# Merging the three per-stage blocks of the macaron kernel (FFN, attention, FFN) into a single block, with semaphore waits in place of the stage barriers

A Trainium2 kernel in raw Bass, reviewed for correctness before it was run.

## The reference

~~~python
import numpy as np
import jax
import jax.numpy as jnp
def _softmax(x, axis=-1):
    return jax.nn.softmax(x, axis=axis)
def _gelu(x):
    return jax.nn.gelu(x, approximate=True)
def _silu(x):
    return jax.nn.silu(x)
def _sigmoid(x):
    return jax.nn.sigmoid(x)
def _layernorm(x, axis=-1, eps=1e-05):
    m = jnp.mean(x, axis=axis, keepdims=True)
    v = jnp.var(x, axis=axis, keepdims=True)
    return (x - m) / jnp.sqrt(v + eps)
def _scatter_add(tgt, idx, src, axis=0):
    return tgt.at[idx].add(src)
def _segment_sum(src, seg, n):
    return jax.ops.segment_sum(src, seg, n)
kernel_name = 'mk_macaron_d1_jaxref_r8_032874'
def setup_inputs(seed: int=0):
    np.random.seed(seed)
    _w = jnp.asarray
    def _L0_attn_setup():
        import jax, jax.numpy as jnp
        import numpy as np
        BATCH, SEQ, D_MODEL, N_HEADS, D_HEAD = (2, 256, 256, 16, 128)
        ATTN_SCALE = np.sqrt(D_HEAD).astype(np.float32)
        IGNORE = jnp.float32(-100000.0)
        key = jax.random.key(seed)
        ks = jax.random.split(key, 5)
        init = 1.0 / np.sqrt(D_MODEL)
        return {'x': jax.random.normal(ks[0], (BATCH, SEQ, D_MODEL), jnp.float32), 'W_Q': jax.random.normal(ks[1], (N_HEADS, D_MODEL, D_HEAD), jnp.float32) * init, 'W_K': jax.random.normal(ks[2], (N_HEADS, D_MODEL, D_HEAD), jnp.float32) * init, 'W_V': jax.random.normal(ks[3], (N_HEADS, D_MODEL, D_HEAD), jnp.float32) * init, 'W_O': jax.random.normal(ks[4], (N_HEADS, D_HEAD, D_MODEL), jnp.float32) * init, 'b_Q': jnp.zeros((N_HEADS, D_HEAD), jnp.float32), 'b_K': jnp.zeros((N_HEADS, D_HEAD), jnp.float32), 'b_V': jnp.zeros((N_HEADS, D_HEAD), jnp.float32), 'b_O': jnp.zeros((D_MODEL,), jnp.float32)}
    _L0_attn_in = _L0_attn_setup()
    def _L0_ffn_setup():
        import jax, jax.numpy as jnp
        import numpy as np
        H = 256
        E = 8
        TOP_K = 2
        I_MOE = 176
        I_SH = 704
        BS, NT = (2, 64)
        key = jax.random.key(seed)
        ks = jax.random.split(key, 7)
        s = lambda d: (1.0 / np.sqrt(d)).astype(np.float32)
        return {'hidden_states': jax.random.normal(ks[0], (BS, NT, H), jnp.float32), 'gate_w': jax.random.normal(ks[1], (E, H), jnp.float32) * s(H), 'w1': jax.random.normal(ks[2], (E, 2 * I_MOE, H), jnp.float32) * s(H), 'w2': jax.random.normal(ks[3], (E, H, I_MOE), jnp.float32) * s(I_MOE), 'shared_gate_up_w': jax.random.normal(ks[4], (2 * I_SH, H), jnp.float32) * s(H), 'shared_down_w': jax.random.normal(ks[5], (H, I_SH), jnp.float32) * s(I_SH), 'shared_gate_w': jax.random.normal(ks[6], (1, H), jnp.float32) * s(H)}
    _L0_ffn_in = _L0_ffn_setup()
    _d = {'L0_attn_x': _L0_attn_in['x'], 'L0_attn_W_Q': _L0_attn_in['W_Q'], 'L0_attn_W_K': _L0_attn_in['W_K'], 'L0_attn_W_V': _L0_attn_in['W_V'], 'L0_attn_W_O': _L0_attn_in['W_O'], 'L0_attn_b_Q': _L0_attn_in['b_Q'], 'L0_attn_b_K': _L0_attn_in['b_K'], 'L0_attn_b_V': _L0_attn_in['b_V'], 'L0_attn_b_O': _L0_attn_in['b_O'], 'L0_ffn_gate_w': _L0_ffn_in['gate_w'], 'L0_ffn_w1': _L0_ffn_in['w1'], 'L0_ffn_w2': _L0_ffn_in['w2'], 'L0_ffn_shared_gate_up_w': _L0_ffn_in['shared_gate_up_w'], 'L0_ffn_shared_down_w': _L0_ffn_in['shared_down_w'], 'L0_ffn_shared_gate_w': _L0_ffn_in['shared_gate_w']}
    _x0 = _d['L0_attn_x']
    _d['L0_attn_x'] = jax.random.normal(jax.random.fold_in(jax.random.key(seed), 1), (4, 256, 256), dtype=_x0.dtype)
    del _x0
    return _d
def reference(L0_attn_x, L0_attn_W_Q, L0_attn_W_K, L0_attn_W_V, L0_attn_W_O, L0_attn_b_Q, L0_attn_b_K, L0_attn_b_V, L0_attn_b_O, L0_ffn_gate_w, L0_ffn_w1, L0_ffn_w2, L0_ffn_shared_gate_up_w, L0_ffn_shared_down_w, L0_ffn_shared_gate_w):
    def _L0_attn_ref(x, W_Q, W_K, W_V, W_O, b_Q, b_K, b_V, b_O):
        import jax, jax.numpy as jnp
        import numpy as np
        BATCH, SEQ, D_MODEL, N_HEADS, D_HEAD = (2, 256, 256, 16, 128)
        ATTN_SCALE = np.sqrt(D_HEAD).astype(np.float32)
        IGNORE = jnp.float32(-100000.0)
        q = jnp.einsum('bpd,hde->bphe', x, W_Q) + b_Q
        k = jnp.einsum('bpd,hde->bphe', x, W_K) + b_K
        v = jnp.einsum('bpd,hde->bphe', x, W_V) + b_V
        scores = jnp.einsum('bqhe,bkhe->bhqk', q, k) / ATTN_SCALE
        S = x.shape[1]
        causal = jnp.tril(jnp.ones((S, S), bool))
        scores = jnp.where(causal, scores, IGNORE)
        attn = jax.nn.softmax(scores, axis=-1)
        z = jnp.einsum('bkhe,bhqk->bqhe', v, attn)
        out = jnp.einsum('bqhe,hed->bqd', z, W_O) + b_O
        return out
    def _L0_ffn_ref(hidden_states, gate_w, w1, w2, shared_gate_up_w, shared_down_w, shared_gate_w):
        import jax, jax.numpy as jnp
        import numpy as np
        H = 256
        E = 8
        TOP_K = 2
        I_MOE = 176
        I_SH = 704
        BS, NT = (2, 64)
        bs, nt, h = hidden_states.shape
        x = hidden_states.reshape(-1, h)
        T = x.shape[0]
        gu = x @ shared_gate_up_w.T
        g, u = jnp.split(gu, 2, axis=-1)
        shared = jax.nn.silu(g) * u @ shared_down_w.T
        shared = jax.nn.sigmoid(x @ shared_gate_w.T) * shared
        logits = x @ gate_w.T
        probs = jax.nn.softmax(logits.astype(jnp.float32), axis=-1)
        top_w, top_i = jax.lax.top_k(probs, TOP_K)
        top_w = top_w / jnp.sum(top_w, axis=-1, keepdims=True)
        combine = jnp.zeros((T, E), top_w.dtype).at[jnp.arange(T)[:, None], top_i].set(top_w)
        gu_e = jnp.einsum('th,eih->tei', x, w1)
        ge, ue = jnp.split(gu_e, 2, axis=-1)
        he = jax.nn.silu(ge) * ue
        ye = jnp.einsum('tei,ehi->teh', he, w2)
        out = jnp.einsum('teh,te->th', ye, combine.astype(x.dtype)) + shared
        return out.reshape(bs, nt, h)
    x = L0_attn_x
    x = x + 0.5 * _L0_ffn_ref(_layernorm(x, axis=-1), L0_ffn_gate_w, L0_ffn_w1, L0_ffn_w2, L0_ffn_shared_gate_up_w, L0_ffn_shared_down_w, L0_ffn_shared_gate_w)
    x = x + _L0_attn_ref(_layernorm(x, axis=-1), L0_attn_W_Q, L0_attn_W_K, L0_attn_W_V, L0_attn_W_O, L0_attn_b_Q, L0_attn_b_K, L0_attn_b_V, L0_attn_b_O)
    x = x + 0.5 * _L0_ffn_ref(_layernorm(x, axis=-1), L0_ffn_gate_w, L0_ffn_w1, L0_ffn_w2, L0_ffn_shared_gate_up_w, L0_ffn_shared_down_w, L0_ffn_shared_gate_w)
    return x
_drawn_inputs = setup_inputs
def setup_inputs(seed=0):
    import zlib
    import numpy as np
    out = dict(_drawn_inputs(seed))
    spreads = {'L0_attn_b_Q': (0.0, 0.1),
     'L0_attn_b_K': (0.0, 0.1),
     'L0_attn_b_V': (0.0, 0.1),
     'L0_attn_b_O': (0.0, 0.1)}
    factors = {}
    for name, (base, spread) in spreads.items():
        noise = np.random.default_rng([zlib.crc32(name.encode()), seed]).standard_normal(out[name].shape)
        drawn = base * np.exp(spread * noise) if base else spread * noise
        out[name] = jnp.asarray(drawn.astype(out[name].dtype))
    for name, factor in factors.items():
        out[name] = (out[name] * factor).astype(out[name].dtype)
    return out
~~~

## The kernel before

This version passed the check below.

Parts that the change does not touch are left out, as marked.

~~~python
import numpy as np
import concourse.bass as bass
from concourse import mybir
from contextlib import ExitStack
FP32 = mybir.dt.float32
FP32R = mybir.dt.float32r
BF16 = mybir.dt.bfloat16
I32 = mybir.dt.int32
ALU = mybir.AluOpType
ACT = mybir.ActivationFunctionType
AX = mybir.AxisListType
P = 128
BATCH, SEQ, D = 4, 256, 256
TOK = BATCH * SEQ
NT = TOK // P
KD = D // P
HALF = 512
NE = 8
TOP_K = 2
IM = 176
IC = IM // 2
ISH = 704
SC = -(-ISH // P)
LASTW = ISH - (SC - 1) * P
assert 2 * LASTW == P
CH = 2 * KD * P
WGU = 2 * KD * ISH
STW = 3 * D
NG = NE + 1
NH, DH = 16, 128
NP = NH // 2
NM = TOP_K * NT + NE - 1
VOID = -(-NM // NT) * NT
AHEAD = 4
WARM = (24, 4, 8)
STEPS = 6
OUT_LAG = 9
XR = 6
YR = 6
NST = 4
NIN = 8
EPS = 1e-5
IGNORE = -100000.0
BIG = 3.0e38
INV_SCALE = 1.0 / float(np.sqrt(np.float32(DH)))
POOL_FIRST = {"normed": (2, 3, 5, 6, 7), "assigned": (9, 10, 11), "hot": (12, 13), "gather1": (18,),
              "gather2": (19,), "gather3": (20, 21, 22)}
POOL_SECOND = {"normed": (0, 1, 2), "assigned": (3,), "hot": (4, 5)}
LOWS_FIRST = {"stats1": (1,), "mul0": (4,), "mul6": (8,), "mul7": (14, 15), "mul8": (16,), "out3": (17,)}
LOWS_SECOND = {"mul7": (6, 7)}
HIGHS_FIRST = {"turn0": (1, 2), "logits0": (3, 4, 5), "silu0": (6, 7, 8), "turn1": (9,), "silu2": (10,),
               "logits1": (11, 12), "silu3": (13, 14, 15), "silu5": (16, 17), "high5": (18,), "silu6": (19,),
               "silu7": (20, 21, 22)}
HIGHS_SECOND = {"turn1": (0, 1), "logits1": (2, 3), "silu3": (4, 5), "silu5": (6, 7)}
XN_OUT_FIRST, XN_OUT_SECOND = (9, 12), (1, 3)
R1 = 8
C_ID = 0
C_DESC = C_ID + P
C_M128 = C_DESC + NE
C_LT = C_M128 + NT
C_MI = C_LT + NE * NE
C_MP = C_MI + NM
C_P = C_MP + NM
C_J = C_P + 1
C_VOID = C_J + TOP_K * NT
C_ZERO = C_VOID + NM
C_U = C_ZERO + 1
C_ONE = C_U + P
C_COL = C_ONE + P
C_MASK = C_COL + P
C_N = C_MASK + 3 * P
# ... lines 72 to 92 left out
def macaron(nc, x_in, consts, wgate, wgu, wd, w1, w2, wqkv, wo, bqkv, bo, out):
    ctx = ExitStack()
    with ctx:
        def sbuf(name, shape, dt=FP32, stack=ctx):
            return stack.enter_context(nc.sbuf_tensor(name, shape, dt))
        def sem(name):
            return ctx.enter_context(nc.semaphore(name))
        xd = nc.dram_tensor("x_normed", (TOK, D), FP32, kind="Internal").ap()
        yd = nc.dram_tensor("y_by_token", (VOID * P + TOP_K * TOK, D), FP32, kind="Internal").ap()
        HT = NT // 2
# ... lines 103 to 119 left out
        rstd = sbuf("rstd", [P, NT])
        power = sbuf("power", [P, 2, HT])
        bank = [ctx.enter_context(nc.psum_tensor(f"bank{b}", [P, HALF], FP32)) for b in range(8)]
        ident = cst[:, C_ID:C_ID + P]
        Y_BUF = (2, 3, 0, 1, 4, 5, 2, 3)
        s_y = [sem(f"s_y{b}") for b in range(6)]
        y_in = [0] * 6
        s_xe = [sem(f"s_xe{b}") for b in range(XR)]
        s_yst = [sem(f"s_yst{b}") for b in range(YR)]
        s_in = [sem(f"s_in{b}") for b in range(NIN)]
        in_uses = [0] * NIN
        QKV = 3 * KD * 2 * DH
        area = sbuf("area", [P, NST * STW])
        assert QKV + 2 * D <= NST * STW and QKV + 2 * TOK + 2 * D <= 2 * NE * D
        w_raw, wo_raw = area[:, 0:QKV], area[:, QKV:QKV + 2 * D]
        bias_all = sbuf("bias_all", [P, 3, NH])
        s_b = sem("a_bias")
        s_wraw = sem("a_wraw")
        s_woraw = sem("a_woraw")
        s_qh = sem("a_wh")
        s_ql = sem("a_wl")
        def attn_w(t, kind):
            if kind == "w":
                return t[:, 0:QKV].rearrange("p (t k e) -> p t k e", t=3, k=KD)
            if kind == "z":
                return t[:, QKV:QKV + 2 * TOK].rearrange("p (h n) -> p h n", h=2)
            return t[:, QKV + 2 * TOK:QKV + 2 * TOK + 2 * D].rearrange("p (h n) -> p h n", h=2)
        def split_matmuls(pe, psum, lhs, rhs, first, last):
            pe.matmul(psum, lhs[0], rhs[0], start=first, stop=False)
            pe.matmul(psum, lhs[0], rhs[1], start=False, stop=False)
# ... lines 150 to 190 left out
        def norm_low(dve, s, half, banks):
            cols = slice(half * HALF, (half + 1) * HALF)
            for k in range(KD):
                dve.wait_ge(s["xth"], KD * half + k + 1)
                dve.tensor_tensor(xT_l[:, k, cols], bank[banks[k]][:, :], xT_h[:, k, cols].bitcast(FP32),
                                  ALU.subtract).then_inc(s["xtl"], 1)
        def norm_wait(pe, s, half):
            pe.wait_ge(s["xth"], KD * (half + 1))
            pe.wait_ge(s["xtl"], KD * (half + 1))
        norm1, norm2, norm3 = norm_sems("norm1"), norm_sems("norm2"), norm_sems("norm3")
        def ffn(tag, first, n, after):
            loc = ExitStack()
            with loc:
                def sb(name, shape, dt=FP32):
                    return sbuf(f"{name}_{tag}", shape, dt, loc)
                w2_h = area_h[0:IC, :].rearrange("p (e c d) -> p e c d", e=NE, c=2)
                w2_l = area_l[0:IC, :].rearrange("p (e c d) -> p e c d", e=NE, c=2)
                w2_r = area_r[0:IC, :].rearrange("p (e c d) -> p e c d", e=NE, c=2)
# ... lines 209 to 275 left out
                s_up = sem(f"s_up_{tag}")
                s_silu = sem(f"s_silu_{tag}")
                s_hm = sem(f"s_hm_{tag}")
                s_hh = sem(f"s_hh_{tag}")
                s_hl = sem(f"s_hl_{tag}")
                s_dn = sem(f"s_dn_{tag}")
                s_dnv = sem(f"s_dnv_{tag}")
                s_tx = sem(f"s_tx_{tag}")
                s_txh = sem(f"s_txh_{tag}")
                s_txl = sem(f"s_txl_{tag}")
                s_eu = sem(f"s_eu_{tag}")
                s_es = sem(f"s_es_{tag}")
                s_em = sem(f"s_em_{tag}")
                s_th = sem(f"s_th_{tag}")
                s_thh = sem(f"s_thh_{tag}")
                s_thl = sem(f"s_thl_{tag}")
                s_ed = sem(f"s_ed_{tag}")
                s_ye = sem(f"s_ye_{tag}")
                s_add = sem(f"s_add_{tag}")
                s_out = None if first else sem("s_out")
                def ring_uses(m, depth):
                    return (0 if first else -(-(NM - m % depth) // depth)) + m // depth
                jobs = []
                if first:
                    for c in range(SC - 1):
                        cols = slice(c * CH, (c + 1) * CH if c < SC - 2 else WGU)
# ... lines 302 to 318 left out
                def wait_low(eng, q):
                    if lows(q, False):
                        eng.wait_ge(s_wl, lows(q, False))
                    if lows(q, True):
                        eng.wait_ge(s_wlp, lows(q, True))
                def flat(ap):
                    return ap.rearrange("p a b -> p (a b)") if len(ap.shape) == 3 else ap
                def job_high(act, q):
                    _, raw, high, _ = jobs[q]
                    act.wait_ge(s_in[q % NIN], 16 * (in_uses[q % NIN] + q // NIN + 1))
                    act.activation(flat(high), flat(raw), ACT.Copy).then_inc(s_wh, 1)
                def job_low(eng, q, done):
# ... lines 331 to 349 left out
                def attention_low(pool, t):
                    pool.wait_ge(s_qh, 2 * (t + 1))
                    cols = slice(t * (QKV // 3), (t + 1) * (QKV // 3))
                    ins = pool.tensor_tensor(area_l[:, cols], w_raw[:, cols], area_h[:, cols].bitcast(FP32),
                                             ALU.subtract)
                    if t >= 1:
                        ins.then_inc(s_ql, 1)
                block_ctx = ExitStack()
                block = block_ctx.enter_context(nc.Block())
                @block.sync
                def _(sp):
                    if first:
                        def load_x(j):
                            sp.dma_start(x_res[:, j:j + 2, :], x_in[:, j:j + 2, :]).then_inc(s_x[j // 2], 16)
                        load_x(0)
                        load_x(2)
                        sp.dma_start(cst[:, 0:C_DESC], consts[:, 0:C_DESC]).then_inc(s_cst, 16)
                        sp.dma_start(wg_raw, wgate).then_inc(s_gate_in, 16)
                    for q, (src, raw, _, _) in enumerate(jobs):
                        if q >= NIN:
                            sp.wait_ge(s_wh, q - NIN + 1)
                        sp.dma_start(flat(raw), flat(src)).then_inc(s_in[q % NIN], 16)
                        if first and q == 0:
                            for j in range(HT, NT, 2):
                                load_x(j)
                            sp.dma_start(cst[:, C_DESC:C_N], consts[:, C_DESC:C_N]).then_inc(s_cst2, 16)
                        if q in xn_out:
                            j = xn_out.index(q) * HT
                            sp.wait_ge(n["xn"], j + HT)
                            sp.dma_start(xd.rearrange("(j p) d -> p j d", p=P)[:, j:j + HT, :],
                                         xn[:, j:j + HT, :]).then_inc(s_xd, 16)
                    if after:
                        sp.dma_start(w_raw, wqkv[0]).then_inc(s_wraw, 16)
                        sp.dma_start(bias_all[:, :, :], bqkv).then_inc(s_b, 16)
                        sp.dma_start(wo_raw, wo[0]).then_inc(s_woraw, 16)
                    for b in range(YR):
                        sp.wait_ge(s_yst[b], 16 * ring_uses(b + (NM - 1 - b) // YR * YR, YR) + 16)
                    for j in range(NT):
                        if Y_BUF[j] in Y_BUF[:j]:
                            sp.wait_ge(s_add, pair_added(Y_BUF.index(Y_BUF[j])))
                        sp.dma_start(y_buf(j), yd[VOID * P:, :].rearrange("(t j p) d -> j p t d", t=TOP_K, p=P)[j]
                                     ).then_inc(s_y[Y_BUF[j]], 16)
                    if not first:
                        for j in range(NT):
                            sp.wait_ge(s_add, pair_added(j))
                            sp.wait_ge(s_dnv, j + 1)
                            sp.dma_start(out[:, j, :], x_res[:, j, :]).then_inc(s_out, 16)
                        sp.wait_ge(s_out, 16 * NT)
                @block.gpsimd
                def _(pool):
                    def lows_of(place):
                        for q in lows_pool.get(place, ()):
                            job_low(pool, q, s_wlp)
                    if first:
                        pool.wait_ge(s_power, 2)
                        norm_rstd(pool, n, 0)
# ... lines 406 to 420 left out
                    def scatter(m):
                        pool.wait_ge(s_ye, m + 1)
                        pool.indirect_dma_start(
                            yd, bass.IndirectOffsetOnAxis(ap=place[:, m:m + 1], axis=0),
                            ye[m % YR], None).then_inc(s_yst[m % YR], 16)
                    for m in range(NM + OUT_LAG):
                        if m < NM:
                            gather(m)
                            lows_of(f"gather{m}")
                        if m >= OUT_LAG:
                            scatter(m - OUT_LAG)
                    if after:
                        for t in range(3):
                            attention_low(pool, t)
                        norm_rstd(pool, after, 0)
                @block.scalar
                def _(act):
                    def highs(place):
                        for q in highs_at.get(place, ()):
                            job_high(act, q)
                    if first:
                        act.wait_ge(s_gate_in, 16)
                        act.activation(flat(wg_h[:, :, :]), wg_raw, ACT.Copy).then_inc(s_gh, 1)
# ... lines 444 to 531 left out
                            attention_high(act, t)
                    for c in range(SC + AHEAD, 2 * SC):
                        shared_silu(c)
                        shared_high(c)
                    if after:
                        norm_high(act, after, 0, (4, 5))
                @block.vector
                def _(dve):
                    steps = [0]
                    def link(ins):
                        steps[0] += 1
                        ins.then_inc(s_route, 1)
                        dve.wait_ge(s_route, steps[0])
                    def wide(ap):
# ... lines 546 to 574 left out
                    def shared_out(j):
                        dve.wait_ge(s_dn, j + 1)
                        dve.scalar_tensor_tensor(x_res[:, j, :], bank[6 + j % 2][:, 0:D], gates_r[:, 1, j:j + 1],
                                                 x_res[:, j, :], ALU.mult, ALU.add).then_inc(s_dnv, 1)
                    def slots():
                        dve.wait_ge(s_rank, 1)
# ... lines 581 to 601 left out
                        dve.wait_ge(s_slot, 1)
                        dve.tensor_scalar(slot_tile[:, :], slot_i[:, :], -P, None, ALU.bitwise_and).then_inc(s_slot, 1)
                        dve.tensor_scalar(slot_row[:, :], slot_i[:, :], P - 1, None, ALU.bitwise_and).then_inc(s_slot, 1)
                    def tiles_of_slots():
                        copies = [P, TOP_K * NT, NM]
# ... lines 607 to 669 left out
                        norm_aggr(dve, n, 1)
                        lows_of("stats1")
                        dve.wait_ge(s_cst2, 16)
                        dve.tensor_copy(rank_w[:, :, :].rearrange("p a b -> p (a b)"),
                                        cst[:, C_U:C_ONE + P]).then_inc(s_rw, 1)
                    else:
                        norm_stats(dve, n, 1)
                    dve.memset(assigned[:, NT, :], 0.0).then_inc(s_rw, 1)
                    norm_apply(dve, n, 1)
                    shared_mul(0)
                    lows_of("mul0")
                    shared_mul(1)
                    shared_low(0)
# ... lines 683 to 739 left out
                    def add(h):
                        a, t = divmod(h, TOP_K)
                        for j in (2 * a, 2 * a + 1):
                            if t == 0:
                                dve.wait_ge(s_y[Y_BUF[j]], y_count(j))
                            else:
                                dve.wait_ge(s_add, pair_added(j) - 4 + j % 2 + 1)
                            w = gates_r[:, 0, j:j + 1] if t == 0 else cw2[:, j:j + 1]
                            dve.scalar_tensor_tensor(x_res[:, j, :], y_buf(j)[:, t, :], w, x_res[:, j, :],
                                                     ALU.mult, ALU.add).then_inc(s_add, 1)
                    dve.wait_ge(s_dnv, NT // 2)
                    for c in range(SC + AHEAD, 2 * SC):
                        shared_mul(c)
                        shared_low(c)
                    for a in range(2):
                        for h in range(TOP_K * a, TOP_K * (a + 1)):
                            add(h)
                        if after:
                            dve.wait_ge(s_add, 2 * TOP_K * (a + 1))
                            for j in (2 * a, 2 * a + 1):
                                norm_stat(dve, after, j)
# ... lines 761 to 763 left out
                    if after:
                        norm_aggr(dve, after, 0)
                    dve.wait_ge(s_dnv, NT // 2 + 2)
                    for h in range(NT // 2, NT // 2 + TOP_K):
                        add(h)
# ... lines 769 to 771 left out
                        add(h)
                    if after:
                        norm_low(dve, after, 0, (4, 5))
                    dve.wait_ge(s_add, TOP_K * NT)
                    for j in (NT - 2, NT - 1):
                        shared_out(j)
                @block.tensor
                def _(pe):
                    if first:
                        pe.wait_ge(s_zero, 1)
                        some = token_hot[:, :, :, :].rearrange("p a b c -> p (a b c)")
                        for _ in range(WARM[0]):
                            pe.matmul(bank[7][:, :], some[:, 0:P], some[:, 0:HALF], start=True, stop=True)
                        pe.wait_ge(s_cst, 16)
                        norm_turn(pe, n, 0, (0, 1))
                        for _ in range(WARM[1]):
                            pe.matmul(bank[7][:, :], some[:, 0:P], some[:, 0:HALF], start=True, stop=True)
                        norm_wait(pe, n, 0)
                        pe.wait_ge(s_gh, 1)
                        pe.wait_ge(s_gl, 1)
                    def logits(half):
                        if half:
                            pe.wait_ge(s_lgt_sb, 2)
                        toks = slice(half * HALF, (half + 1) * HALF)
                        for k in range(KD):
                            last = split_matmuls(pe, bank[6][:, :], (wg_h[:, k, :], wg_l[:, k, :]),
                                                 (xT_h[:, k, toks], xT_l[:, k, toks]), k == 0, k == KD - 1)
                        last.then_inc(s_lgt, 1)
                    def shared_up(c, between=None):
                        half, ch = divmod(c, SC)
                        if first and c < SC - 1:
                            pe.wait_ge(s_wh, c + 1)
                            wait_low(pe, c)
                        toks = slice(half * HALF, (half + 1) * HALF)
                        for g in range(2 if ch < SC - 1 else 1):
                            if g and between:
                                between()
                            if c >= 2 and g == 0 and (c - 2) % SC < SC - 1:
                                pe.wait_ge(s_silu, c - 1)
                            elif c >= 2:
                                pe.wait_ge(s_hl, c - 1)
                            for k in range(KD):
                                at = ch * CH + (g * KD + k) * P
                                last = split_matmuls(pe, bank[2 * (c % 2) + g][:, :],
# ... lines 816 to 818 left out
                    def shared_down(half, pair):
                        j0 = 4 * half + 2 * pair
                        for cs in (range(SC - 1), range(SC - 1, SC)):
                            for j in (j0, j0 + 1):
                                if pair and cs[0] == 0:
                                    pe.wait_ge(s_dnv, j - 1)
                                toks = slice((j % 4) * P, (j % 4 + 1) * P)
                                for c in cs:
# ... lines 827 to 843 left out
                    def ranks():
                        pe.wait_ge(s_rw, 2 if first else 1)
                        pe.wait_ge(s_assigned, 1)
                        pe.matmul(bank[5][:, 0:(NT + 1) * NE], rank_w[:, 0, :],
# ... lines 848 to 870 left out
                    shared_up(2)
                    norm_wait(pe, n, 1)
                    logits(1)
                    shared_up(3, route_turn)
# ... lines 875 to 903 left out
                    def inner_turn(m, b):
# ... lines 905 to 908 left out
                        last.then_inc(s_th, 1)
                    def down(m, b, guard=True, more=True):
                        e = expert(e_down)
                        pe.wait_ge(s_thh, m + 1)
# ... lines 913 to 922 left out
                        last.then_inc(s_ed, 1)
                    def step(m, r, b, guard=True, q=0):
                        tile_in(r + 1, 1 - b, q)
                        up(m, b)
# ... lines 927 to 948 left out
                    wait_low(pe, len(jobs) - 1)
                    pe.wait_ge(s_dnv, NT // 2)
                    step(2, 2, 0, False)
                    step(3, 3, 1, False)
# ... lines 953 to 967 left out
                    pe.wait_ge(s_ye, NM)
                    for pair in range(2):
                        shared_down(1, pair)
                    if after:
                        keep_warm(pe, 1, WARM[2])
                        norm_turn(pe, after, 0, (4, 5))
                block_ctx.close()
                for b in Y_BUF:
                    y_in[b] += 1
                for q in range(len(jobs)):
                    in_uses[q % NIN] += 1
        def attention():
            loc = ExitStack()
            with loc:
                def sb(name, shape, dt=FP32):
                    return sbuf(f"{name}_a", shape, dt, loc)
                w_h, zT_h, wo_h = [attn_w(area_h, kind) for kind in "wzo"]
                w_l, zT_l, wo_l = [attn_w(area_l, kind) for kind in "wzo"]
# ... lines 986 to 989 left out
                NS = 5
# ... lines 991 to 994 left out
                pT = [sb(f"pT{b}", [P, 3 * P]) for b in range(2)]
                n = norm2
                s_bo = sem("a_bo")
                s_bp = sem("a_bias_pair")
                s_woh = sem("a_woh")
                s_wol = sem("a_wol")
                s_proj = sem("a_proj")
                s_pa = sem("a_proj_act")
                s_pv = sem("a_proj_dve")
                s_sc = sem("a_scores")
                s_sm = sem("a_masked")
                s_mn = sem("a_min")
                s_e = sem("a_exp")
                s_rr = sem("a_recip")
                s_p = sem("a_probs")
                s_pt = sem("a_pT_psum")
                s_ptv = sem("a_pT")
                s_z = sem("a_z_psum")
                s_zh = sem("a_zh")
                s_zl = sem("a_zl")
                s_o = sem("a_o_psum")
                s_ov = sem("a_o_added")
                U = 2 * BATCH
                PROJ = 12
                ORDER = ("A0 A1 A3 A2 O3 V0 S0 S1 B0 S2 V1 T0 S3 V2 B3 T1 M0 B1 B2 T2 M1 S4 T3 M2 S5 S6 "
                         "V3 M3 S7 T4 O0 T5 M4 M5 T6 O1 M6 T7 O2 M7").split()
                ACT_ORDER = ("A0 A2 V0 E0 B0 E1 T0 V2 E2 E3 T1 Z0 B2 T2 Z1 T3 E4 Z2 E5 Z3 E6 T4 T5 E7 Z4 T6 "
                             "Z5 T7 Z6 Z7").split()
                DVE_ORDER = ("A1 A3 O3 K0 K1 R0 R1 V1 K2 K3 B3 R2 B1 L0 R3 K4 L1 K5 R4 K6 R5 K7 L2 R6 L3 V3 "
                             "O0 R7 L4 L5 O1 L6 O2 L7").split()
                POOL_ORDER = "w4 w5 P0 P1 W0 P2 w0 P3 w1 w2 w3 P4 P5 P6 P7".split()
                BANKED = [item for item in ORDER if item[0] in "ABVO"]
                BANK = {item: at % 2 for at, item in enumerate(BANKED)}
                ON_ACT = [item for item in ACT_ORDER if item[0] in "ABV"]
                ON_DVE = [item for item in DVE_ORDER if item[0] in "ABV"]
                PROJECTED = [item for item in ORDER if item[0] in "ABV"]
                ZB = (2, 7)
                def unit(u):
                    return u // 2, u % 2
                block_ctx = ExitStack()
                block = block_ctx.enter_context(nc.Block())
                @block.sync
                def _(sp):
                    sp.dma_start(bo_sb[:, :], bo.partition_broadcast(P)).then_inc(s_bo, 16)
                    with sp.Fori(1, NP) as i:
                        sp.wait_ge(s_ql, 2 * i)
                        sp.dma_start(w_raw, wqkv[i]).then_inc(s_wraw, 16)
                        sp.wait_ge(s_wol, i)
                        sp.dma_start(wo_raw, wo[i]).then_inc(s_woraw, 16)
                PIECE = QKV // 6
                USERS = ("A0 A1 B0 B1".split(), "A2 A3 B2 B3".split(), "V0 V1 V2 V3".split())
                zero = cst[:, C_ZERO:C_ZERO + 1]
                @block.gpsimd
                def _(pool):
                    def w_flat(t):
                        return t[:, :, :, :].rearrange("p a b c -> p (a b c)")
                    def o_flat(t):
                        return t[:, :, :].rearrange("p a b -> p (a b)")
                    def split_qkv(i, c):
                        if c == 0:
                            pool.wait_ge(s_wraw, 16 * (i + 1))
                        last_use = max(PROJECTED.index(item) for item in USERS[c // 2]) + 1
                        pool.wait_ge(s_proj, PROJ * (i - 1) + last_use)
                        cols = slice(c * PIECE, (c + 1) * PIECE)
                        pool.tensor_tensor(w_flat(w_h)[:, cols], w_raw[:, cols], zero.to_broadcast([P, PIECE]),
# ... lines 1060 to 1073 left out
                    def split_out(i, more):
                        pool.wait_ge(s_woraw, 16 * (i + 1))
                        if more != "first":
                            pool.wait_ge(s_o, BATCH * i)
                        pool.tensor_tensor(o_flat(wo_h), wo_raw, zero.to_broadcast([P, 2 * D]),
                                           ALU.add).then_inc(s_woh, 1)
# ... lines 1080 to 1108 left out
                def proj_out(item):
                    kind, x = item[0], int(item[1])
                    if kind == "V":
                        return v[:, 2 * x:2 * x + 2, :].rearrange("p a b -> p (a b)")
                    half = "AB".index(kind)
                    return qk[:, x // 2, x % 2, half * HALF:(half + 1) * HALF]
                @block.scalar
                def _(act):
                    def proj(i, item):
                        act.wait_ge(s_proj, PROJ * i + PROJECTED.index(item) + 1)
                        src = bank[BANK[item]][:, :]
                        x = int(item[1])
                        if item[0] == "V":
                            act.activation(proj_out(item), src, ACT.Copy).then_inc(s_pa, 1)
# ... lines 1123 to 1147 left out
                    body(0, ACT_ORDER[:2])
                    norm_high(act, n, 1, (5, 6))
                    body(0, ACT_ORDER[2:])
                    with act.Fori(1, NP) as i:
                        body(i, ACT_ORDER)
                    norm_high(act, norm3, 0, (3, 4))
                @block.vector
                def _(dve):
                    norm_stats(dve, n, 1)
                    dve.wait_ge(s_b, 16)
                    dve.tensor_copy(bias[:, :, :], bias_all[:, :, 0:2]).then_inc(s_bp, 1)
                    def proj(i, item):
                        dve.wait_ge(s_proj, PROJ * i + PROJECTED.index(item) + 1)
                        src = bank[BANK[item]][:, :]
                        x = int(item[1])
# ... lines 1163 to 1188 left out
                    def added(i, bt):
                        dve.wait_ge(s_o, BATCH * i + bt + 1)
                        r = x_res[:, 2 * bt:2 * bt + 2, :].rearrange("p a b -> p (a b)")
                        dve.tensor_tensor(r, r, bank[BANK[f"O{bt}"]][:, :], ALU.add).then_inc(s_ov, 1)
                    def body(i, fresh=False, last=False):
                        dve.wait_ge(s_bp, i + 1)
                        for item in DVE_ORDER:
# ... lines 1196 to 1198 left out
                            if fresh and item == "O0":
                                dve.wait_ge(s_bo, 16 + BATCH)
                            if last and item == "L6":
                                dve.wait_ge(s_ov, BATCH * i + 2)
                                norm_stats(dve, norm3, 0)
                            if last and item == "O2":
# ... lines 1205 to 1218 left out
                    next_bias(0)
                    with dve.Fori(1, NP - 1) as i:
                        body(i)
                        next_bias(i)
                    body(NP - 1, last=True)
                    norm_low(dve, norm3, 0, (3, 4))
                    added(NP - 1, BATCH - 1)
                @block.tensor
                def _(pe):
                    def bank_free(i, item, fresh):
                        at = BANKED.index(item)
                        if fresh and at < 2:
                            return
                        if fresh and BANKED[at - 2] == "O3":
                            at -= 2
                        prior = BANKED[at - 2]
                        pair = i if at >= 2 else i - 1
                        if prior[0] == "O":
                            pe.wait_ge(s_ov, BATCH * pair + (int(prior[1]) + 1) % BATCH)
                        elif prior in ON_ACT:
                            pe.wait_ge(s_pa, (PROJ // 2) * pair + ON_ACT.index(prior) + 1)
                        else:
                            pe.wait_ge(s_pv, (PROJ // 2) * pair + ON_DVE.index(prior) + 1)
                    def projected(i, *items):
                        pe.wait_ge(s_pa, (PROJ // 2) * i + max(ON_ACT.index(x) + 1 for x in items if x in ON_ACT))
                        pe.wait_ge(s_pv, (PROJ // 2) * i + max(ON_DVE.index(x) + 1 for x in items if x in ON_DVE))
                    def proj(i, item, fresh):
                        kind, x = item[0], int(item[1])
# ... lines 1247 to 1255 left out
                        else:
# ... lines 1257 to 1259 left out
                            for k in range(KD):
                                last = split_matmuls(pe, b[:, :], (w_h[:, t, k, w], w_l[:, t, k, w]),
                                                     (xT_h[:, k, toks], xT_l[:, k, toks]), k == 0, k == KD - 1)
                        last.then_inc(s_proj, 1)
                    def scores(i, u):
                        bt, h = unit(u)
# ... lines 1266 to 1275 left out
                        pe.matmul(b[:, P:3 * P], q[:, t0 + P:t0 + 2 * P], k[:, t0:t0 + 2 * P],
                                  start=True, stop=True).then_inc(s_sc, 1)
                    def turn(i, u):
                        pe.wait_ge(s_p, 2 * (U * i + u + 1))
# ... lines 1280 to 1285 left out
                    def mix(i, u):
                        bt, h = unit(u)
                        pe.wait_ge(s_ptv, U * i + u + 1)
                        if h == 0:
                            item = f"V{bt}"
                            if item in ON_ACT:
                                pe.wait_ge(s_pa, (PROJ // 2) * i + ON_ACT.index(item) + 1)
                            else:
                                pe.wait_ge(s_pv, (PROJ // 2) * i + ON_DVE.index(item) + 1)
                        if u >= 2:
                            pe.wait_ge(s_zl, U * i + u - 1)
                        e = slice(h * DH, (h + 1) * DH)
                        pe.matmul(bank[ZB[u % 2]][:, 0:2 * P], v[:, 2 * bt, e], pT[u % 2][:, 0:2 * P], start=True, stop=False)
                        pe.matmul(bank[ZB[u % 2]][:, P:2 * P], v[:, 2 * bt + 1, e], pT[u % 2][:, 2 * P:3 * P],
                                  start=False, stop=True).then_inc(s_z, 1)
                    def project(i, bt, fresh=False, end=False):
                        pe.wait_ge(s_zh, U * i + 2 * bt + 2)
                        pe.wait_ge(s_zl, U * i + 2 * bt + 2)
                        if bt == 0:
                            pe.wait_ge(s_wol, i + 1)
                        if end:
                            assert BANKED[-2] == "O1" and BANK["O1"] == BANK["O3"]
                            pe.wait_ge(s_ov, BATCH * i + 2)
                        else:
                            bank_free(i + (bt == BATCH - 1), f"O{bt}", fresh)
                        for j in range(2):
                            toks = slice((2 * bt + j) * P, (2 * bt + j + 1) * P)
                            for h in range(2):
                                last = split_matmuls(pe, bank[BANK[f"O{bt}"]][:, j * D:(j + 1) * D],
                                                     (zT_h[:, h, toks], zT_l[:, h, toks]),
                                                     (wo_h[:, h, :], wo_l[:, h, :]), h == 0, h == 1)
                        last.then_inc(s_o, 1)
                    def body(i, fresh):
                        pe.wait_ge(s_ql, 2 * i + 1)
                        for item in ORDER:
# ... lines 1321 to 1323 left out
                            if fresh and item == "B0":
                                norm_wait(pe, n, 1)
                            if item == "V0":
                                pe.wait_ge(s_ql, 2 * i + 2)
                            if kind in "ABV":
                                proj(i, item, fresh)
                            elif item == "O3":
                                if not fresh:
                                    project(i - 1, x)
                            else:
                                {"S": scores, "T": turn, "M": mix, "O": project}[kind](i, x)
                    body(0, True)
                    with pe.Fori(1, NP) as i:
                        body(i, False)
                    norm_turn(pe, norm3, 0, (3, 4))
                    project(NP - 1, BATCH - 1, end=True)
                block_ctx.close()
        ffn("f0", True, norm1, norm2)
        attention()
        ffn("f1", False, norm3, None)
def kernel(**inputs):
    import concourse.bacc as bacc
    from concourse.bass_utils import run_bass_kernel_spmd
    def chunks(w, rows, p):
        w = w.reshape(*w.shape[:-2], rows // p, p, w.shape[-1])
        return np.moveaxis(w, -2, 0)
    a = {k.removeprefix("L0_"): np.asarray(v) for k, v in inputs.items()}
    gu = a["ffn_shared_gate_up_w"].reshape(2, ISH, KD, P)
# ... lines 1352 to 1375 left out
    for name, arr in arrays.items():
        arr = np.ascontiguousarray(arr)
        ins[f"in_{name}"] = arr
        aps[name] = nc.dram_tensor(f"in_{name}", arr.shape, mybir.dt.from_np(arr.dtype), kind="ExternalInput").ap()
    aps["out"] = nc.dram_tensor("out_0", (P, NT, D), FP32, kind="ExternalOutput").ap()
# ... lines 1381 to 1384 left out
~~~

## The change

The change removes the all-engine synchronisation between the first FFN, attention and the second FFN. Each stage function now returns five per-engine routines, and one `nc.Block()` runs them back to back on each engine, so an engine can enter the next stage while others finish the last one. The hazards the barriers used to cover are handled by waits on counters moved to kernel scope: `s_proj`, `s_o`, `s_ov`, `s_dnvs`, `s_adds`, plus extra `norm_wait` calls. Ring counts are snapshotted per stage so that deferred emission sees the right bases.

~~~diff
--- before.py
+++ after.py
@@ -122,13 +122,14 @@
         bank = [ctx.enter_context(nc.psum_tensor(f"bank{b}", [P, HALF], FP32)) for b in range(8)]
         ident = cst[:, C_ID:C_ID + P]
         Y_BUF = (2, 3, 0, 1, 4, 5, 2, 3)
         s_y = [sem(f"s_y{b}") for b in range(6)]
-        y_in = [0] * 6
+        y_before = [0] * 6
         s_xe = [sem(f"s_xe{b}") for b in range(XR)]
         s_yst = [sem(f"s_yst{b}") for b in range(YR)]
         s_in = [sem(f"s_in{b}") for b in range(NIN)]
-        in_uses = [0] * NIN
+        in_before = [0] * NIN
+        s_dnvs, s_adds = [{t: sem(f"{x}_{t}") for t in ("f0", "f1")} for x in ("s_dnv", "s_add")]
         QKV = 3 * KD * 2 * DH
         area = sbuf("area", [P, NST * STW])
         assert QKV + 2 * D <= NST * STW and QKV + 2 * TOK + 2 * D <= 2 * NE * D
         w_raw, wo_raw = area[:, 0:QKV], area[:, QKV:QKV + 2 * D]
@@ -137,8 +138,12 @@
         s_wraw = sem("a_wraw")
         s_woraw = sem("a_woraw")
         s_qh = sem("a_wh")
         s_ql = sem("a_wl")
+        s_proj = sem("a_proj")
+        s_o = sem("a_o_psum")
+        s_ov = sem("a_o_added")
+        PROJ = 12
         def attn_w(t, kind):
             if kind == "w":
                 return t[:, 0:QKV].rearrange("p (t k e) -> p t k e", t=3, k=KD)
             if kind == "z":
@@ -198,8 +203,9 @@
             pe.wait_ge(s["xth"], KD * (half + 1))
             pe.wait_ge(s["xtl"], KD * (half + 1))
         norm1, norm2, norm3 = norm_sems("norm1"), norm_sems("norm2"), norm_sems("norm3")
         def ffn(tag, first, n, after):
+            y_in, in_uses = list(y_before), list(in_before)
             loc = ExitStack()
             with loc:
                 def sb(name, shape, dt=FP32):
                     return sbuf(f"{name}_{tag}", shape, dt, loc)
@@ -278,9 +284,9 @@
                 s_hm = sem(f"s_hm_{tag}")
                 s_hh = sem(f"s_hh_{tag}")
                 s_hl = sem(f"s_hl_{tag}")
                 s_dn = sem(f"s_dn_{tag}")
-                s_dnv = sem(f"s_dnv_{tag}")
+                s_dnv = s_dnvs[tag]
                 s_tx = sem(f"s_tx_{tag}")
                 s_txh = sem(f"s_txh_{tag}")
                 s_txl = sem(f"s_txl_{tag}")
                 s_eu = sem(f"s_eu_{tag}")
@@ -290,9 +296,9 @@
                 s_thh = sem(f"s_thh_{tag}")
                 s_thl = sem(f"s_thl_{tag}")
                 s_ed = sem(f"s_ed_{tag}")
                 s_ye = sem(f"s_ye_{tag}")
-                s_add = sem(f"s_add_{tag}")
+                s_add = s_adds[tag]
                 s_out = None if first else sem("s_out")
                 def ring_uses(m, depth):
                     return (0 if first else -(-(NM - m % depth) // depth)) + m // depth
                 jobs = []
@@ -353,20 +359,21 @@
                     ins = pool.tensor_tensor(area_l[:, cols], w_raw[:, cols], area_h[:, cols].bitcast(FP32),
                                              ALU.subtract)
                     if t >= 1:
                         ins.then_inc(s_ql, 1)
-                block_ctx = ExitStack()
-                block = block_ctx.enter_context(nc.Block())
-                @block.sync
-                def _(sp):
+                def run_sp(sp):
                     if first:
                         def load_x(j):
                             sp.dma_start(x_res[:, j:j + 2, :], x_in[:, j:j + 2, :]).then_inc(s_x[j // 2], 16)
                         load_x(0)
                         load_x(2)
                         sp.dma_start(cst[:, 0:C_DESC], consts[:, 0:C_DESC]).then_inc(s_cst, 16)
                         sp.dma_start(wg_raw, wgate).then_inc(s_gate_in, 16)
                     for q, (src, raw, _, _) in enumerate(jobs):
+                        if not first and q == 0:
+                            sp.wait_ge(s_proj, PROJ * NP)
+                        if not first and q == QKV // (2 * D):
+                            sp.wait_ge(s_o, BATCH * NP)
                         if q >= NIN:
                             sp.wait_ge(s_wh, q - NIN + 1)
                         sp.dma_start(flat(raw), flat(src)).then_inc(s_in[q % NIN], 16)
                         if first and q == 0:
@@ -394,10 +401,9 @@
                             sp.wait_ge(s_add, pair_added(j))
                             sp.wait_ge(s_dnv, j + 1)
                             sp.dma_start(out[:, j, :], x_res[:, j, :]).then_inc(s_out, 16)
                         sp.wait_ge(s_out, 16 * NT)
-                @block.gpsimd
-                def _(pool):
+                def run_pool(pool):
                     def lows_of(place):
                         for q in lows_pool.get(place, ()):
                             job_low(pool, q, s_wlp)
                     if first:
@@ -432,10 +438,9 @@
                     if after:
                         for t in range(3):
                             attention_low(pool, t)
                         norm_rstd(pool, after, 0)
-                @block.scalar
-                def _(act):
+                def run_act(act):
                     def highs(place):
                         for q in highs_at.get(place, ()):
                             job_high(act, q)
                     if first:
@@ -534,10 +539,9 @@
                         shared_silu(c)
                         shared_high(c)
                     if after:
                         norm_high(act, after, 0, (4, 5))
-                @block.vector
-                def _(dve):
+                def run_dve(dve):
                     steps = [0]
                     def link(ins):
                         steps[0] += 1
                         ins.then_inc(s_route, 1)
@@ -672,8 +676,9 @@
                         dve.wait_ge(s_cst2, 16)
                         dve.tensor_copy(rank_w[:, :, :].rearrange("p a b -> p (a b)"),
                                         cst[:, C_U:C_ONE + P]).then_inc(s_rw, 1)
                     else:
+                        dve.wait_ge(s_ov, BATCH * NP)
                         norm_stats(dve, n, 1)
                     dve.memset(assigned[:, NT, :], 0.0).then_inc(s_rw, 1)
                     norm_apply(dve, n, 1)
                     shared_mul(0)
@@ -774,10 +779,9 @@
                         norm_low(dve, after, 0, (4, 5))
                     dve.wait_ge(s_add, TOP_K * NT)
                     for j in (NT - 2, NT - 1):
                         shared_out(j)
-                @block.tensor
-                def _(pe):
+                def run_pe(pe):
                     if first:
                         pe.wait_ge(s_zero, 1)
                         some = token_hot[:, :, :, :].rearrange("p a b c -> p (a b c)")
                         for _ in range(WARM[0]):
@@ -788,8 +792,10 @@
                             pe.matmul(bank[7][:, :], some[:, 0:P], some[:, 0:HALF], start=True, stop=True)
                         norm_wait(pe, n, 0)
                         pe.wait_ge(s_gh, 1)
                         pe.wait_ge(s_gl, 1)
+                    else:
+                        norm_wait(pe, n, 0)
                     def logits(half):
                         if half:
                             pe.wait_ge(s_lgt_sb, 2)
                         toks = slice(half * HALF, (half + 1) * HALF)
@@ -805,8 +811,10 @@
                         toks = slice(half * HALF, (half + 1) * HALF)
                         for g in range(2 if ch < SC - 1 else 1):
                             if g and between:
                                 between()
+                            if not first and c == 0 and g == 0:
+                                pe.wait_ge(s_ov, BATCH * NP)
                             if c >= 2 and g == 0 and (c - 2) % SC < SC - 1:
                                 pe.wait_ge(s_silu, c - 1)
                             elif c >= 2:
                                 pe.wait_ge(s_hl, c - 1)
@@ -970,13 +978,13 @@
                         shared_down(1, pair)
                     if after:
                         keep_warm(pe, 1, WARM[2])
                         norm_turn(pe, after, 0, (4, 5))
-                block_ctx.close()
                 for b in Y_BUF:
-                    y_in[b] += 1
+                    y_before[b] += 1
                 for q in range(len(jobs)):
-                    in_uses[q % NIN] += 1
+                    in_before[q % NIN] += 1
+            return run_sp, run_pool, run_act, run_dve, run_pe
         def attention():
             loc = ExitStack()
             with loc:
                 def sb(name, shape, dt=FP32):
@@ -997,9 +1005,8 @@
                 s_bo = sem("a_bo")
                 s_bp = sem("a_bias_pair")
                 s_woh = sem("a_woh")
                 s_wol = sem("a_wol")
-                s_proj = sem("a_proj")
                 s_pa = sem("a_proj_act")
                 s_pv = sem("a_proj_dve")
                 s_sc = sem("a_scores")
                 s_sm = sem("a_masked")
@@ -1011,12 +1018,9 @@
                 s_ptv = sem("a_pT")
                 s_z = sem("a_z_psum")
                 s_zh = sem("a_zh")
                 s_zl = sem("a_zl")
-                s_o = sem("a_o_psum")
-                s_ov = sem("a_o_added")
                 U = 2 * BATCH
-                PROJ = 12
                 ORDER = ("A0 A1 A3 A2 O3 V0 S0 S1 B0 S2 V1 T0 S3 V2 B3 T1 M0 B1 B2 T2 M1 S4 T3 M2 S5 S6 "
                          "V3 M3 S7 T4 O0 T5 M4 M5 T6 O1 M6 T7 O2 M7").split()
                 ACT_ORDER = ("A0 A2 V0 E0 B0 E1 T0 V2 E2 E3 T1 Z0 B2 T2 Z1 T3 E4 Z2 E5 Z3 E6 T4 T5 E7 Z4 T6 "
                              "Z5 T7 Z6 Z7").split()
@@ -1030,12 +1034,9 @@
                 PROJECTED = [item for item in ORDER if item[0] in "ABV"]
                 ZB = (2, 7)
                 def unit(u):
                     return u // 2, u % 2
-                block_ctx = ExitStack()
-                block = block_ctx.enter_context(nc.Block())
-                @block.sync
-                def _(sp):
+                def run_sp(sp):
                     sp.dma_start(bo_sb[:, :], bo.partition_broadcast(P)).then_inc(s_bo, 16)
                     with sp.Fori(1, NP) as i:
                         sp.wait_ge(s_ql, 2 * i)
                         sp.dma_start(w_raw, wqkv[i]).then_inc(s_wraw, 16)
@@ -1043,10 +1044,9 @@
                         sp.dma_start(wo_raw, wo[i]).then_inc(s_woraw, 16)
                 PIECE = QKV // 6
                 USERS = ("A0 A1 B0 B1".split(), "A2 A3 B2 B3".split(), "V0 V1 V2 V3".split())
                 zero = cst[:, C_ZERO:C_ZERO + 1]
-                @block.gpsimd
-                def _(pool):
+                def run_pool(pool):
                     def w_flat(t):
                         return t[:, :, :, :].rearrange("p a b c -> p (a b c)")
                     def o_flat(t):
                         return t[:, :, :].rearrange("p a b -> p (a b)")
@@ -1111,10 +1111,9 @@
                     if kind == "V":
                         return v[:, 2 * x:2 * x + 2, :].rearrange("p a b -> p (a b)")
                     half = "AB".index(kind)
                     return qk[:, x // 2, x % 2, half * HALF:(half + 1) * HALF]
-                @block.scalar
-                def _(act):
+                def run_act(act):
                     def proj(i, item):
                         act.wait_ge(s_proj, PROJ * i + PROJECTED.index(item) + 1)
                         src = bank[BANK[item]][:, :]
                         x = int(item[1])
@@ -1150,10 +1149,11 @@
                     body(0, ACT_ORDER[2:])
                     with act.Fori(1, NP) as i:
                         body(i, ACT_ORDER)
                     norm_high(act, norm3, 0, (3, 4))
-                @block.vector
-                def _(dve):
+                def run_dve(dve):
+                    dve.wait_ge(s_adds["f0"], TOP_K * NT)
+                    dve.wait_ge(s_dnvs["f0"], NT)
                     norm_stats(dve, n, 1)
                     dve.wait_ge(s_b, 16)
                     dve.tensor_copy(bias[:, :, :], bias_all[:, :, 0:2]).then_inc(s_bp, 1)
                     def proj(i, item):
@@ -1222,10 +1222,9 @@
                         next_bias(i)
                     body(NP - 1, last=True)
                     norm_low(dve, norm3, 0, (3, 4))
                     added(NP - 1, BATCH - 1)
-                @block.tensor
-                def _(pe):
+                def run_pe(pe):
                     def bank_free(i, item, fresh):
                         at = BANKED.index(item)
                         if fresh and at < 2:
                             return
@@ -1331,17 +1330,37 @@
                                 if not fresh:
                                     project(i - 1, x)
                             else:
                                 {"S": scores, "T": turn, "M": mix, "O": project}[kind](i, x)
+                    norm_wait(pe, n, 0)
                     body(0, True)
                     with pe.Fori(1, NP) as i:
                         body(i, False)
                     norm_turn(pe, norm3, 0, (3, 4))
                     project(NP - 1, BATCH - 1, end=True)
-                block_ctx.close()
-        ffn("f0", True, norm1, norm2)
-        attention()
-        ffn("f1", False, norm3, None)
+            return run_sp, run_pool, run_act, run_dve, run_pe
+        stages = ffn("f0", True, norm1, norm2), attention(), ffn("f1", False, norm3, None)
+        with nc.Block() as block:
+            @block.sync
+            def _(sp):
+                for run_sp, _, _, _, _ in stages:
+                    run_sp(sp)
+            @block.gpsimd
+            def _(pool):
+                for _, run_pool, _, _, _ in stages:
+                    run_pool(pool)
+            @block.scalar
+            def _(act):
+                for _, _, run_act, _, _ in stages:
+                    run_act(act)
+            @block.vector
+            def _(dve):
+                for _, _, _, run_dve, _ in stages:
+                    run_dve(dve)
+            @block.tensor
+            def _(pe):
+                for _, _, _, _, run_pe in stages:
+                    run_pe(pe)
 def kernel(**inputs):
     import concourse.bacc as bacc
     from concourse.bass_utils import run_bass_kernel_spmd
     def chunks(w, rows, p):
~~~

## The check

The check is the build for the chip, then a run in the instruction-level simulator with its race detector on. The run must end, and the outputs must be finite and agree with the reference within bounds. The ways it can end:

A. it passes
B. a data race: two accesses to the same memory (SBUF, PSUM or DRAM) that nothing orders, a PSUM bank conflict among them
C. a semaphore race: a wait that different increments can meet, or an increment or clear that is not ordered with a wait and can change what the wait sees
D. deadlock or hang: instructions wait on each other for ever, whether the build finds the cycle, the simulator stops, or the run times out
E. NaN or inf turns up in an output or on the way
F. wrong values: finite, but they differ from the reference by more than the check allows
G. a read of memory that was never written or still holds another tile's data, or an access out of bounds
H. the build refuses the kernel: no space, an operand or instruction that the hardware rules do not allow, or a check of the builder such as low-precision accumulation
I. the chip stops the program with an error

## The review, before the run

**Deferred emission.** `y_in, in_uses = list(y_before), list(in_before)` snapshots the bases before the end-of-stage increments. f1 therefore sees f0's totals and f0 keeps zeros. The moved semaphores exist once each.

**x_res.** Attention's DVE waits for `s_adds["f0"]` at 16 and `s_dnvs["f0"]` at 8 before `norm_stats(dve, n, 1)`. f1's DVE waits for `s_ov` at 32. The last `added(NP-1, 3)` brings `s_ov` to exactly 4·8. Safe.

**xT and turn banks.** `norm_wait(pe, n, 0)` heads PE's work in attention and in f1. It covers half 0 of xT, high and low, and the ACT/DVE reads of banks (4,5) and (3,4).

**PSUM, f0 to attention.**
- A0 and A1 enter banks 0 and 1 unguarded, but PE has already passed `s_ye` at NM and the hidden chunks for `shared_down`.
- DVE may still be reading banks 6 and 7 in `shared_out(6/7)`. Bank 6 is next written by the half-1 turn, which needs DVE's later `norm_stats`.
- S0 needs A1 and A3 evacuated by DVE, and bank 7 (`ZB`) comes later still.

**PSUM, attention to f1.**
- Banks 2 and 7 are drained because O3 waits on `s_zh` and `s_zl`.
- Banks 0 and 1 are guarded by the new `s_ov` wait in `shared_up(0)`.
- Bank 6 for `logits(0)` should be free after M7 and T7.

**area_h / area_l.** f1 jobs 0..2 cover columns 0..1535, the QKV weights, and wait for `s_proj` at 96. Job 3 starts at column 1536, the z and wo region, and waits for `s_o` at 32. Both counts are final. In the other direction, the first `split_out` writes expert 7's columns. Pool is past `scatter(NM-1)`, hence past every down matmul.

**w_raw.** The looped load waits for `s_ql` at 2, which f0's Pool reaches after its last read.

**DRAM.** f1's `xd` store follows `s_proj`. PE consumed every gather before that point. `yd` is rewritten much later.

**Progress.** No new wait depends on a later action of its own engine, and none forms a visible cycle.

**Stage-local SBUF.** This is the place of least trust. Each stage still allocates inside `with loc:`, and the stack is released before the routines run. f0, attention and f1 locals therefore share addresses, and the barrier used to separate them.

Most first writes are ordered transitively:
- DVE's `bias` copy follows its final f0 work. `norm_low` has already tied it to PE's `norm_turn`.
- ACT's qk writes follow `s_proj`, and very likely `s_bp`.
- f1's local writes follow PE's last attention work or `s_ov`.

One write has no such chain. Attention's SP routine opens with `sp.dma_start(bo_sb[:, :], bo.partition_broadcast(P))`, with no wait before it. SP's last f0 knowledge is that all scatters are complete (`s_yst`) and that `s_add` has reached `pair_added(1)`.

That orders the routing and expert buffers. It does not order:
- the y loads SP has just issued, or the adds for later pairs;
- `gates_r` and `cw2`;
- the shared hidden chunks `SC + AHEAD` to `2*SC - 1` that ACT and DVE still write;
- the half-1 hidden data that `shared_down(1, pair)` reads.

`bo_sb` takes about 1 KiB per partition. qk and v take about 24 KiB, so it probably lies near offset 24 KiB or at the start of the local area. If the shared hidden high and low parts are f0 locals holding a full half, they take about 24 KiB alone, and y buffers may be there too. Overlap with something live is more likely than not. The f0 declarations are not shown, so this cannot be settled by address. If any live buffer overlaps, the DMA write is unordered against PE, ACT or DVE, and the detector should report it before values are compared. A wait on `s_dnvs["f0"]` at NT before that DMA would close it.

**Numerics and shapes.** Arithmetic, layouts and dtypes are unchanged.

Chances: A 0.41, B 0.46, C 0.03, D 0.03, E 0.01, F 0.02, G 0.02, H 0.02, I 0.00.

Forecast: B

## The result

The version failed with a data race.

~~~text
RaceCondition: Single-core race (core 0)
WRITE(bo_sb_a) without proper synchronization with prior op READ(hT_l_f0) which is PE instruction #688, but this WRITE is only synchronized with PE instructions through #661. The current op is SDMA packets on HWDGE queue of SP (qSPDynamicHW) engines 0,1,2,3,4,5,6,7,8,9,10,11,12,13,14,15 (#43 on engine 0).
Prior Instruction I-3813 :  PE Matmult out=[dt.float32@bank7_set:[[512, 128], [1, 256]]] in=[dt.float32r@wd_h_set+768:[[1536, 128], [1, 256]], dt.float32r@hT_l_f0_set+1664:[[3072, 128], [1, 128]]] start_tensor_calc=False stop_tensor_calc=False tile_size=(128, 128) tile_position=(0, 0) 
Current Instruction I-120 :  SP DMACopy out=[dt.float32@bo_sb_a_set:[[256, 128], [1, 256]]] in=[dt.float32@in_bo_set:[[0, 128], [1, 256]]] queue=qSPDynamicHW mode=Copy oob_is_err=True cce_op=AluOpType.bypass single_packet=False ant_dge_precooked=True  update:S[a_bo]+=16
~~~

## The repair

A later version passed the same check. Against the failing version:

~~~diff
--- before.py
+++ after.py
@@ -1030,18 +1030,19 @@
                 BANKED = [item for item in ORDER if item[0] in "ABVO"]
                 BANK = {item: at % 2 for at, item in enumerate(BANKED)}
                 ON_ACT = [item for item in ACT_ORDER if item[0] in "ABV"]
                 ON_DVE = [item for item in DVE_ORDER if item[0] in "ABV"]
                 PROJECTED = [item for item in ORDER if item[0] in "ABV"]
                 ZB = (2, 7)
                 def unit(u):
                     return u // 2, u % 2
                 def run_sp(sp):
+                    sp.wait_ge(n["xt"], KD)
                     sp.dma_start(bo_sb[:, :], bo.partition_broadcast(P)).then_inc(s_bo, 16)
                     with sp.Fori(1, NP) as i:
                         sp.wait_ge(s_ql, 2 * i)
                         sp.dma_start(w_raw, wqkv[i]).then_inc(s_wraw, 16)
                         sp.wait_ge(s_wol, i)
                         sp.dma_start(wo_raw, wo[i]).then_inc(s_woraw, 16)
                 PIECE = QKV // 6
                 USERS = ("A0 A1 B0 B1".split(), "A2 A3 B2 B3".split(), "V0 V1 V2 V3".split())
                 zero = cst[:, C_ZERO:C_ZERO + 1]
~~~

## Why

**The shared bytes.** Each stage allocates its local SBUF tensors under `loc = ExitStack()` and `with loc:`. The routines are now returned, and they are run after that stack has closed. Locals of different stages can therefore receive the same addresses. The message shows that `bo_sb_a` and `hT_l_f0` do share bytes.

Before the change, `block_ctx.close()` at the end of the first FFN stood between their uses. The change removed it. It gave new waits to DVE and PE at the head of attention, but none to SP. Attention's SP routine still opened with

`sp.dma_start(bo_sb[:, :], bo.partition_broadcast(P)).then_inc(s_bo, 16)`

**What SP knew at that point.**
- The loop over `s_yst` makes SP wait for all scatters. Each scatter follows `s_ye`, so SP is ordered after PE's last expert `down`.
- SP then waits on `s_add` for the two reused y buffers and issues its y loads. The adds come from DVE, and the ones SP waits for say nothing about PE's closing `shared_down` matmuls.
- PE, after `pe.wait_ge(s_ye, NM)`, still runs `shared_down(1, pair)` for both pairs. Those matmuls read `hT_l_f0`. No wait on SP's path depends on them.

**The numbers.**
- The stationary operand is at `hT_l_f0_set+1664` in a row of 3072 = 6 · 512. Since 1664 = 3 · 512 + 128, this is chunk 3, second token tile. The weight offset 768 = 3 · 256 agrees.
- The output is bank 7, so j is odd. With j % 4 = 1, j is 1 or 5.
- Half 0 is excluded. PE waits `s_dnv` at `NT // 2` before `step(2, 2, 0, False)`, so half 0's down matmuls lie before the experts' last ones. The read is therefore j = 5, in `shared_down(1, 0)`.
- If one split is three matmuls (its last lines are left out), j = 4 takes 5 · 3 = 15. The third matmul of chunk 3 for j = 5 is then number 15 + 12 = 27. The message gives 688 − 661 = 27, so #661 fits the last matmul before these `shared_down` calls, if nothing but matmuls is counted; the lines that would show which matmul that is are left out.

**The repair.** Its only line is `sp.wait_ge(n["xt"], KD)`, placed before the DMA, with `n = norm2`. The body of `norm_turn` is left out. By its name and the count `KD`, `xt` is what PE's half-0 turn increments. That turn, `norm_turn(pe, after, 0, (4, 5))`, is PE's last f0 work and stands after both `shared_down` calls. Matmuls complete in program order, so both increments mean that every read of `hT_l_f0` is over.

This is a real ordering edge, so it cures the race. The turn needs only f0's work, and none of that waits for `s_bo`, so no cycle arises. The passing run agrees.

**Not settled.** The addresses are not printed. Whether other unordered accesses existed in the failing version is not shown, because the checker stopped at this one. After the repair none was reported. The new wait does not order the DMA after DVE's last `shared_out` calls, so it relies on the present layout, in which `bo_sb` does not collide with what those still read.

## On a chip

The fault can do harm on a chip: the bias DMA may overwrite hidden values that PE has yet to read, which would give wrong second-half FFN results with no error raised. The Trainium skill's page "Trainium Architecture — The Big Picture" says that engines run in parallel and synchronise only through semaphores, and the code has none here. How often the DMA would land first is not shown.

## The review in hindsight

The forecast was right, and the cause is the one named. The step that decided it was asking what SP knows on entering attention: "One write has no such chain", followed by the `bo_sb` line and the item "the half-1 hidden data that `shared_down(1, pair)` reads". The message reports exactly that pair.

The list of unordered accesses was too wide in one place. It counted "the shared hidden chunks `SC + AHEAD` to `2*SC - 1` that ACT and DVE still write". In DVE's code the loop with `shared_mul(c)` and `shared_low(c)` over those chunks stands before every `add(h)`, and SP has waited on `s_add`. DVE's writes of the hidden data were therefore ordered before the DMA; PE's closing reads were not.

The overlap was left as likelihood because the f0 declarations are omitted, which is fair. The proposed wait on `s_dnvs["f0"]` at `NT` would also order the reads, since each `shared_out` waits on `s_dn`; it is stricter than the repair taken and was not run.

## What to carry to other kernels

When barriers between stages are removed, list the writes each engine and each DMA queue makes to reused bytes in the next stage, beginning with its first, and for each find the semaphores that order it after every earlier reader and writer of those bytes. Tensors with different names count too, because stage-local buffers freed at the end of a scope can share addresses. A queue that only issues loads is easily forgotten: here SP was ordered after the scatters and some adds, but not after PE's closing matmuls. In this case a wait on the last work of PE, which read the old data, closed the reported gap; whether other engines or DMAs still use the same bytes has to be checked separately.
